# DLRM tower kernel: reordered pick matmuls and table loads, tile-0 evacuation moved to the Vector engine, and layer 2's ReLU split over two engines and two PSUM tensors

A Trainium2 kernel in raw Bass, reviewed for correctness before it was run.

## The reference

~~~python
import numpy as np
import jax
import jax.numpy as jnp
def _softmax(x, axis=-1):
    return jax.nn.softmax(x, axis=axis)
def _gelu(x):
    return jax.nn.gelu(x, approximate=True)
def _silu(x):
    return jax.nn.silu(x)
def _sigmoid(x):
    return jax.nn.sigmoid(x)
def _layernorm(x, axis=-1, eps=1e-05):
    m = jnp.mean(x, axis=axis, keepdims=True)
    v = jnp.var(x, axis=axis, keepdims=True)
    return (x - m) / jnp.sqrt(v + eps)
def _scatter_add(tgt, idx, src, axis=0):
    return tgt.at[idx].add(src)
def _segment_sum(src, seg, n):
    return jax.ops.segment_sum(src, seg, n)
kernel_name = 'mk_dlrm_tower_d1_rec_r8_bf24d7'
def setup_inputs(seed: int=0):
    np.random.seed(seed)
    _w = jnp.asarray
    def _rec_inputs():
        import jax
        import jax.numpy as jnp
        _tk = jax.random.key(seed)
        ids = jnp.stack([jax.random.randint(jax.random.fold_in(_tk, 200 + f), (512,), 0, v, jnp.int32) for f, v in enumerate([1000, 12500, 1250, 1250, 1250, 1250, 1000, 12500, 1000, 1250, 1000, 1000, 12500, 125000, 12500, 1000, 12500, 1000, 12500, 12500, 1000, 1000, 12500, 1000, 1000, 1250])], axis=1)
        tbl_0 = 0.05 * jax.random.normal(jax.random.fold_in(_tk, 500 + 0), (1000, 128), jnp.float32)
        tbl_1 = 0.05 * jax.random.normal(jax.random.fold_in(_tk, 500 + 1), (12500, 128), jnp.float32)
        tbl_2 = 0.05 * jax.random.normal(jax.random.fold_in(_tk, 500 + 2), (1250, 128), jnp.float32)
        tbl_3 = 0.05 * jax.random.normal(jax.random.fold_in(_tk, 500 + 3), (1250, 128), jnp.float32)
        tbl_4 = 0.05 * jax.random.normal(jax.random.fold_in(_tk, 500 + 4), (1250, 128), jnp.float32)
        tbl_5 = 0.05 * jax.random.normal(jax.random.fold_in(_tk, 500 + 5), (1250, 128), jnp.float32)
        tbl_6 = 0.05 * jax.random.normal(jax.random.fold_in(_tk, 500 + 6), (1000, 128), jnp.float32)
        tbl_7 = 0.05 * jax.random.normal(jax.random.fold_in(_tk, 500 + 7), (12500, 128), jnp.float32)
        tbl_8 = 0.05 * jax.random.normal(jax.random.fold_in(_tk, 500 + 8), (1000, 128), jnp.float32)
        tbl_9 = 0.05 * jax.random.normal(jax.random.fold_in(_tk, 500 + 9), (1250, 128), jnp.float32)
        tbl_10 = 0.05 * jax.random.normal(jax.random.fold_in(_tk, 500 + 10), (1000, 128), jnp.float32)
        tbl_11 = 0.05 * jax.random.normal(jax.random.fold_in(_tk, 500 + 11), (1000, 128), jnp.float32)
        tbl_12 = 0.05 * jax.random.normal(jax.random.fold_in(_tk, 500 + 12), (12500, 128), jnp.float32)
        tbl_13 = 0.05 * jax.random.normal(jax.random.fold_in(_tk, 500 + 13), (125000, 128), jnp.float32)
        tbl_14 = 0.05 * jax.random.normal(jax.random.fold_in(_tk, 500 + 14), (12500, 128), jnp.float32)
        tbl_15 = 0.05 * jax.random.normal(jax.random.fold_in(_tk, 500 + 15), (1000, 128), jnp.float32)
        tbl_16 = 0.05 * jax.random.normal(jax.random.fold_in(_tk, 500 + 16), (12500, 128), jnp.float32)
        tbl_17 = 0.05 * jax.random.normal(jax.random.fold_in(_tk, 500 + 17), (1000, 128), jnp.float32)
        tbl_18 = 0.05 * jax.random.normal(jax.random.fold_in(_tk, 500 + 18), (12500, 128), jnp.float32)
        tbl_19 = 0.05 * jax.random.normal(jax.random.fold_in(_tk, 500 + 19), (12500, 128), jnp.float32)
        tbl_20 = 0.05 * jax.random.normal(jax.random.fold_in(_tk, 500 + 20), (1000, 128), jnp.float32)
        tbl_21 = 0.05 * jax.random.normal(jax.random.fold_in(_tk, 500 + 21), (1000, 128), jnp.float32)
        tbl_22 = 0.05 * jax.random.normal(jax.random.fold_in(_tk, 500 + 22), (12500, 128), jnp.float32)
        tbl_23 = 0.05 * jax.random.normal(jax.random.fold_in(_tk, 500 + 23), (1000, 128), jnp.float32)
        tbl_24 = 0.05 * jax.random.normal(jax.random.fold_in(_tk, 500 + 24), (1000, 128), jnp.float32)
        tbl_25 = 0.05 * jax.random.normal(jax.random.fold_in(_tk, 500 + 25), (1250, 128), jnp.float32)
        _rk = jax.random.fold_in(_tk, 7)
        r_dense_features = -0.000520686 + 1.00062 * jax.random.normal(jax.random.fold_in(_rk, 101), (512, 128), jnp.float32)
        W_top1 = 0.0405887 * jax.random.normal(jax.random.fold_in(_tk, 801), (607, 512), jnp.float32)
        W_top2 = 0.0441942 * jax.random.normal(jax.random.fold_in(_tk, 802), (512, 256), jnp.float32)
        W_top3 = 0.0625 * jax.random.normal(jax.random.fold_in(_tk, 803), (256, 1), jnp.float32)
        b_top1 = jnp.zeros((512,), jnp.float32)
        b_top2 = jnp.zeros((256,), jnp.float32)
        return (r_dense_features, ids, tbl_0, tbl_1, tbl_2, tbl_3, tbl_4, tbl_5, tbl_6, tbl_7, tbl_8, tbl_9, tbl_10, tbl_11, tbl_12, tbl_13, tbl_14, tbl_15, tbl_16, tbl_17, tbl_18, tbl_19, tbl_20, tbl_21, tbl_22, tbl_23, tbl_24, tbl_25, W_top1, b_top1, W_top2, b_top2, W_top3)
    r_dense_features, ids, tbl_0, tbl_1, tbl_2, tbl_3, tbl_4, tbl_5, tbl_6, tbl_7, tbl_8, tbl_9, tbl_10, tbl_11, tbl_12, tbl_13, tbl_14, tbl_15, tbl_16, tbl_17, tbl_18, tbl_19, tbl_20, tbl_21, tbl_22, tbl_23, tbl_24, tbl_25, W_top1, b_top1, W_top2, b_top2, W_top3 = _rec_inputs()
    def _L0_rec_setup():
        import jax, jax.numpy as jnp
        import numpy as np
        NUM_SPARSE = 26
        EMBED_DIM = 128
        BATCH = 2048
        key = jax.random.key(seed)
        k1, k2 = jax.random.split(key)
        dense_features = jax.random.normal(k1, (BATCH, EMBED_DIM), dtype=jnp.float32)
        sparse_features = jax.random.normal(k2, (BATCH, NUM_SPARSE, EMBED_DIM), dtype=jnp.float32)
        return {'dense_features': dense_features, 'sparse_features': sparse_features}
    _L0_rec_all = _L0_rec_setup()
    _L0_rec_in = {k: v for k, v in _L0_rec_all.items() if k in ()}
    del _L0_rec_all
    return {'r_dense_features': r_dense_features, 'ids': ids, 'tbl_0': tbl_0, 'tbl_1': tbl_1, 'tbl_2': tbl_2, 'tbl_3': tbl_3, 'tbl_4': tbl_4, 'tbl_5': tbl_5, 'tbl_6': tbl_6, 'tbl_7': tbl_7, 'tbl_8': tbl_8, 'tbl_9': tbl_9, 'tbl_10': tbl_10, 'tbl_11': tbl_11, 'tbl_12': tbl_12, 'tbl_13': tbl_13, 'tbl_14': tbl_14, 'tbl_15': tbl_15, 'tbl_16': tbl_16, 'tbl_17': tbl_17, 'tbl_18': tbl_18, 'tbl_19': tbl_19, 'tbl_20': tbl_20, 'tbl_21': tbl_21, 'tbl_22': tbl_22, 'tbl_23': tbl_23, 'tbl_24': tbl_24, 'tbl_25': tbl_25, 'W_top1': W_top1, 'b_top1': b_top1, 'W_top2': W_top2, 'b_top2': b_top2, 'W_top3': W_top3}
def reference(r_dense_features, ids, tbl_0, tbl_1, tbl_2, tbl_3, tbl_4, tbl_5, tbl_6, tbl_7, tbl_8, tbl_9, tbl_10, tbl_11, tbl_12, tbl_13, tbl_14, tbl_15, tbl_16, tbl_17, tbl_18, tbl_19, tbl_20, tbl_21, tbl_22, tbl_23, tbl_24, tbl_25, W_top1, b_top1, W_top2, b_top2, W_top3):
    import jax
    import jax.numpy as jnp
    def _L0_rec_ref(dense_features, sparse_features):
        import jax, jax.numpy as jnp
        import numpy as np
        NUM_SPARSE = 26
        EMBED_DIM = 128
        BATCH = 2048
        F = NUM_SPARSE + 1
        combined = jnp.concatenate([dense_features[:, None, :], sparse_features], axis=1)
        interactions = jnp.einsum('bfd,bgd->bfg', combined, combined)
        iu, ju = jnp.triu_indices(F, k=1)
        interactions_flat = interactions[:, iu, ju]
        return jnp.concatenate([dense_features, interactions_flat], axis=1)
    e = jnp.stack([tbl_0[ids[:, 0]], tbl_1[ids[:, 1]], tbl_2[ids[:, 2]], tbl_3[ids[:, 3]], tbl_4[ids[:, 4]], tbl_5[ids[:, 5]], tbl_6[ids[:, 6]], tbl_7[ids[:, 7]], tbl_8[ids[:, 8]], tbl_9[ids[:, 9]], tbl_10[ids[:, 10]], tbl_11[ids[:, 11]], tbl_12[ids[:, 12]], tbl_13[ids[:, 13]], tbl_14[ids[:, 14]], tbl_15[ids[:, 15]], tbl_16[ids[:, 16]], tbl_17[ids[:, 17]], tbl_18[ids[:, 18]], tbl_19[ids[:, 19]], tbl_20[ids[:, 20]], tbl_21[ids[:, 21]], tbl_22[ids[:, 22]], tbl_23[ids[:, 23]], tbl_24[ids[:, 24]], tbl_25[ids[:, 25]]], axis=1)
    z = _L0_rec_ref(r_dense_features, e)
    z = z.reshape(z.shape[0], -1)
    h = jnp.concatenate([z, r_dense_features], axis=1)
    h = jnp.maximum(h @ W_top1 + b_top1, 0.0)
    h = jnp.maximum(h @ W_top2 + b_top2, 0.0)
    y = h @ W_top3
    return y
_drawn_inputs = setup_inputs
def setup_inputs(seed=0):
    import zlib
    import numpy as np
    out = dict(_drawn_inputs(seed))
    spreads = {'b_top1': (0.0, 0.1), 'b_top2': (0.0, 0.1)}
    factors = {}
    for name, (base, spread) in spreads.items():
        noise = np.random.default_rng([zlib.crc32(name.encode()), seed]).standard_normal(out[name].shape)
        drawn = base * np.exp(spread * noise) if base else spread * noise
        out[name] = jnp.asarray(drawn.astype(out[name].dtype))
    for name, factor in factors.items():
        out[name] = (out[name] * factor).astype(out[name].dtype)
    return out
~~~

## The kernel before

This version passed the check below.

~~~python
from contextlib import ExitStack
import concourse.bass as bass
from concourse import mybir
F32 = mybir.dt.float32
F32R = mybir.dt.float32r
I32 = mybir.dt.int32
ALU = mybir.AluOpType
ACT = mybir.ActivationFunctionType
P = 128
QUAD = 32
QUADS = P // QUAD
BLOCKS = 2
SLOTS_PER_BANK = 4
T_BANKS = 2
PICK_CHUNKS = 8
DVE_CHUNKS = 6
MAX_PICKED = 9
def dlrm_tower(nc, dense, ids, pick_ids, pick_tables, tables, w_pairs, w_dense, b1, w2, b2, w3, out):
    B, D = dense.shape
    NG = len(tables)
    NP, V, _ = pick_tables.shape
    PV = V // PICK_CHUNKS
    SLOTS = 1 + NG
    NF = SLOTS + NP
    ND = (NF - 1) // 2
    NW = NF + ND
    KP, KC, H1 = w_pairs.shape
    FC = NF // KC
    H2 = w2.shape[1]
    N1, N2 = H1 // P, H2 // P
    NH = N1 // 2
    TILES = B // P
    QUARTETS = [list(range(s, min(s + SLOTS_PER_BANK, SLOTS))) for s in range(0, SLOTS, SLOTS_PER_BANK)]
    NQ = len(QUARTETS)
    RUN = P // QUADS // BLOCKS
    LAST = 2 - NP % 2
    NL = NP - LAST
    assert D == P and B == 512 and NF % 2 == 1 and NF <= QUAD and KP == FC * ND and RUN * QUAD == 512
    assert V % PICK_CHUNKS == 0 and PV <= P and NL >= 4 and TILES == 4 and N1 % 2 == 0 and N2 == 2
    gram_dram = [nc.dram_tensor(f"gram_dram{i}", (NF, NW, P), F32, kind="Internal").ap() for i in range(2)]
    with ExitStack() as ctx:
        def sb(name, shape, dt=F32):
            return ctx.enter_context(nc.sbuf_tensor(name, shape, dt))
        def psum(name, shape):
            return ctx.enter_context(nc.psum_tensor(name, shape, F32))
        def sem(name):
            return ctx.enter_context(nc.semaphore(name))
        table = [sb(f"table{i}", [PV, PICK_CHUNKS, D]) for i in range(2)]
        table_hi = [sb(f"table_hi{i}", [PV, PICK_CHUNKS, D], F32R) for i in range(2)]
        table_lo = [sb(f"table_lo{i}", [PV, PICK_CHUNKS, D], F32R) for i in range(2)]
        wanted = [sb(f"wanted{i}", [PV, B], I32) for i in range(2)]
        row_number = sb("row_number", [PV, PICK_CHUNKS])
        distance = sb("distance", [PV, PICK_CHUNKS - DVE_CHUNKS, B])
        row_negated = sb("row_negated", [PV, PICK_CHUNKS])
        onehot = [sb(f"onehot{i}", [PV, PICK_CHUNKS, B], F32R) for i in range(2)]
        picked_t = sb("picked_t", [P, NP, B])
        ids_sb = sb("ids_sb", [P, TILES, NG], I32)
        rows = [sb(f"rows{i}", [P, SLOTS, D]) for i in range(2)]
        identity = sb("identity", [P, P])
        feat_t = [sb(f"feat_t{i}", [P, P, QUAD]) for i in range(2)]
        dense_t = sb("dense_t", [P, TILES, P])
        gram = [sb(f"gram{i}", [NF, NF, P]) for i in range(2)]
        pairs = [sb(f"pairs{i}", [KP, KC, P]) for i in range(2)]
        w_pairs_sb = sb("w_pairs_sb", [KP, KC, H1])
        w_dense_sb = sb("w_dense_sb", [P, 2, H1])
        w_dense_sum = sb("w_dense_sum", [P, H1])
        w2_sb = sb("w2_sb", [P, N1, H2])
        w3_sb = sb("w3_sb", [P, N2])
        b1_sb = sb("b1_sb", [P, N1])
        b2_sb = sb("b2_sb", [P, N2])
        h1 = [sb(f"h1_{i}", [P, N1, P]) for i in range(2)]
        h2 = [sb(f"h2_{i}", [P, N2, P]) for i in range(2)]
        y_all = sb("y_all", [1, B])
        transposed_ps = [psum(f"transposed_ps{i}", [P, SLOTS_PER_BANK, P]) for i in range(T_BANKS)]
        gram_ps = [psum(f"gram_ps{k}", [P, 512]) for k in range(BLOCKS)]
        h1_ps = [psum(f"h1_ps{i}", [P, B]) for i in range(2)]
        h2_ps = [psum(f"h2_ps{i}", [P, N2 + 1, P]) for i in range(2)]
        picked_ps = h1_ps
        table_loaded = [sem(f"table_loaded{i}") for i in range(2)]
        wanted_loaded = [sem(f"wanted_loaded{i}") for i in range(2)]
        row_number_made = sem("row_number_made")
        hi_made = sem("hi_made")
        lo_made = sem("lo_made")
        onehot_made_dve = sem("onehot_made_dve")
        row_negated_made = sem("row_negated_made")
        distance_made = sem("distance_made")
        onehot_made_act = sem("onehot_made_act")
        picked = sem("picked")
        picked_copied = sem("picked_copied")
        picked_placed = sem("picked_placed")
        ids_loaded = sem("ids_loaded")
        dense_loaded = [sem(f"dense_loaded{i}") for i in range(2)]
        weights_loaded = sem("weights_loaded")
        identity_zeroed = sem("identity_zeroed")
        identity_made = sem("identity_made")
        gathered = [[sem(f"gathered{i}_{f}") for f in range(NG)] for i in range(2)]
        transposed = sem("transposed")
        evacuated = sem("evacuated")
        pads_zeroed = sem("pads_zeroed")
        weights_summed = sem("weights_summed")
        dense_t_made = sem("dense_t_made")
        gram_done = sem("gram_done")
        gram_copied_act = sem("gram_copied_act")
        gram_copied_dve = sem("gram_copied_dve")
        gram_written = [sem(f"gram_written{i}") for i in range(2)]
        repeats_written = [sem(f"repeats_written{i}") for i in range(2)]
        pairs_read = [[sem(f"pairs_read{i}_{c}") for c in range(KC)] for i in range(2)]
        layer1_done = [sem(f"layer1_done{half}") for half in range(2)]
        layer2_done = sem("layer2_done")
        layer3_done = sem("layer3_done")
        h1_made_act = sem("h1_made_act")
        h1_made_dve = sem("h1_made_dve")
        h2_made = sem("h2_made")
        y_made = sem("y_made")
        out_written = sem("out_written")
        def wait_after_first(engine, semaphore, count):
            if not isinstance(count, int) or count > 0:
                engine.wait_ge(semaphore, count)
        def gram_from(k, j):
            return gram_ps[k][QUAD * j:QUAD * j + NF, :].rearrange("f (r g) -> f g r", g=QUAD)[:, 0:NF, :]
        def gram_to(t, k, j):
            return gram[t % 2][:, :, QUAD * j + RUN * k:QUAD * j + RUN * (k + 1)]
        block = ctx.enter_context(nc.Block())
        N_WEIGHT_DMAS = 6
        @block.sync
        def _(sp):
            def load_table(kk, i):
                k = 2 * kk + i
                wait_after_first(sp, lo_made, k - 1)
                wait_after_first(sp, onehot_made_act, k - 1)
                sp.dma_start(wanted[i][:], pick_ids[bass.ds(k, 1), :].to_broadcast([PV, B])).then_inc(wanted_loaded[i], 16)
                sp.dma_start(table[i][:], pick_tables[bass.ds(k, 1), :, :].rearrange(
                    "o (p c) d -> p (o c) d", c=PICK_CHUNKS)).then_inc(table_loaded[i], 16)
            def load_dense(t):
                if t > 1:
                    sp.wait_ge(transposed, NQ * (t - 2) + 1)
                sp.dma_start(rows[t % 2][:, 0, :], dense[t * P:(t + 1) * P, :]).then_inc(dense_loaded[t % 2], 16)
            sp.dma_start(ids_sb[:], ids.rearrange("(t p) f -> p t f", p=P)).then_inc(ids_loaded, 16)
            load_table(0, 1)
            load_dense(0)
            load_dense(1)
            with sp.Fori(1, NP // 2) as kk:
                load_table(kk, 0)
                load_table(kk, 1)
            if NP % 2:
                load_table(NP // 2, 0)
            sp.dma_start(w_pairs_sb[:], w_pairs).then_inc(weights_loaded, 16)
            sp.dma_start(w_dense_sb[:], w_dense).then_inc(weights_loaded, 16)
            sp.dma_start(w2_sb[:], w2.rearrange("(c p) n -> p c n", p=P)).then_inc(weights_loaded, 16)
            sp.dma_start(w3_sb[:], w3).then_inc(weights_loaded, 16)
            sp.dma_start(b1_sb[:], b1).then_inc(weights_loaded, 16)
            sp.dma_start(b2_sb[:], b2).then_inc(weights_loaded, 16)
            for t in range(TILES):
                i = t % 2
                if t + 2 < TILES:
                    load_dense(t + 2)
                sp.wait_ge(gram_copied_act, BLOCKS * (t + 1))
                sp.wait_ge(gram_copied_dve, BLOCKS * (t + 1))
                sp.dma_start(gram_dram[i][:, 0:NF, :], gram[i][:, :, :]).then_inc(gram_written[i], 16)
                sp.wait_ge(gram_written[i], 16 * (t // 2 + 1))
                sp.wait_ge(repeats_written[i], 16 * (t // 2 + 1))
                for c in range(KC):
                    src = bass.AP(tensor=gram_dram[i].tensor, offset=gram_dram[i].offset + (c * FC * (NW + 1) + 1) * P,
                                  ap=[[(NW + 1) * P, FC], [P, ND], [1, P]])
                    sp.dma_start(pairs[i][:, c, :], src).then_inc(pairs_read[i][c], 16)
            sp.wait_ge(y_made, TILES)
            sp.dma_start(out, y_all[:]).then_inc(out_written, 16)
            sp.wait_ge(out_written, 16)
        @block.gpsimd
        def _(pool):
            pool.iota(row_number[:], [[1, PICK_CHUNKS]], base=0, channel_multiplier=PICK_CHUNKS,
                      allow_small_or_imprecise_dtypes=True).then_inc(row_number_made, 1)
            pool.memset(identity[:], 0.0).then_inc(identity_zeroed, 1)
            pool.wait_ge(identity_zeroed, 1)
            pool.affine_select(out=identity[:], in_=identity[:], compare_op=ALU.not_equal, fill=1.0, base=0,
                               pattern=[[-1, P]], channel_multiplier=1).then_inc(identity_made, 1)
            pool.wait_ge(ids_loaded, 16)
            for t in range(TILES):
                for f in range(NG):
                    q = (f + 1) // SLOTS_PER_BANK
                    if t > 1 and (f == 0 or (f + 1) % SLOTS_PER_BANK == 0):
                        pool.wait_ge(transposed, NQ * (t - 2) + q + 1)
                    pool.indirect_dma_start(
                        rows[t % 2][:, f + 1, :], None, tables[f],
                        bass.IndirectOffsetOnAxis(ap=ids_sb[:, t, f:f + 1], axis=0)).then_inc(gathered[t % 2][f], 16)
        @block.tensor
        def _(pe):
            def pick(kk, i):
                k = 2 * kk + i
                wait_after_first(pe, picked_copied, k - 1)
                pe.wait_ge(hi_made, k + 1)
                for c in range(PICK_CHUNKS):
                    if c < DVE_CHUNKS:
                        pe.wait_ge(onehot_made_dve, DVE_CHUNKS * k + c + 1)
                    elif c == DVE_CHUNKS:
                        pe.wait_ge(onehot_made_act, k + 1)
                    nc.tensor.matmul(picked_ps[i][:], table_hi[i][:, c, :], onehot[i][:, c, :], start=c == 0, stop=False)
                pe.wait_ge(lo_made, k + 1)
                for c in range(PICK_CHUNKS):
                    last = nc.tensor.matmul(picked_ps[i][:], table_lo[i][:, c, :], onehot[i][:, c, :],
                                            start=False, stop=c == PICK_CHUNKS - 1)
                last.then_inc(picked, 1)
            def transpose_quartet(t, q):
                m = NQ * t + q
                if m >= T_BANKS:
                    pe.wait_ge(evacuated, m - T_BANKS + 1)
                for n, slot in enumerate(QUARTETS[q]):
                    if slot == 0:
                        pe.wait_ge(dense_loaded[t % 2], 16 * (t // 2 + 1))
                    else:
                        pe.wait_ge(gathered[t % 2][slot - 1], 16 * (t // 2 + 1))
                    last = nc.tensor.transpose(transposed_ps[m % T_BANKS][:, n, :], rows[t % 2][:, slot, :], identity[:])
                last.then_inc(transposed, 1)
            def gram_products(t, k):
                if k == 0:
                    pe.wait_ge(evacuated, NQ * (t + 1))
                    pe.wait_ge(picked_placed, t + 2)
                if t > 0:
                    pe.wait_ge(gram_copied_act, BLOCKS * (t - 1) + k + 1)
                    pe.wait_ge(gram_copied_dve, BLOCKS * (t - 1) + k + 1)
                for r in range(RUN):
                    for j in range(QUADS):
                        sample = QUAD * j + RUN * k + r
                        last = nc.tensor.matmul(
                            gram_ps[k][QUAD * j:QUAD * (j + 1), r * QUAD:(r + 1) * QUAD],
                            feat_t[t % 2][:, sample, :], feat_t[t % 2][:, sample, :],
                            start=True, stop=True, tile_position=(0, QUAD * j))
                last.then_inc(gram_done, 1)
            def layer1_dense(t):
                if t > 0:
                    pe.wait_ge(h1_made_act, NH * t)
                    pe.wait_ge(h1_made_dve, NH * t)
                pe.wait_ge(dense_t_made, t + 1)
                for n in range(N1):
                    half, m = divmod(n, NH)
                    nc.tensor.matmul(h1_ps[half][:, m * P:(m + 1) * P], w_dense_sum[:, n * P:(n + 1) * P],
                                     dense_t[:, t, :], start=m == 0, stop=False, skip_group_check=True)
            def layer1_pairs(t):
                for c in range(KC):
                    pe.wait_ge(pairs_read[t % 2][c], 16 * (t // 2 + 1))
                    for n in range(N1):
                        half, m = divmod(n, NH)
                        last = nc.tensor.matmul(h1_ps[half][:, m * P:(m + 1) * P], w_pairs_sb[:, c, n * P:(n + 1) * P],
                                                pairs[t % 2][:, c, :], start=False, stop=c == KC - 1, skip_group_check=True)
                        if c == KC - 1 and m == NH - 1:
                            last.then_inc(layer1_done[half], 1)
            def layer2(t):
                if t > 1:
                    pe.wait_ge(y_made, t - 1)
                for n in range(N1):
                    half, m = divmod(n, NH)
                    pe.wait_ge(h1_made_dve if half else h1_made_act, NH * t + m + 1)
                    for m in range(N2):
                        last = nc.tensor.matmul(h2_ps[t % 2][:, m, :], w2_sb[:, n, m * P:(m + 1) * P], h1[t % 2][:, n, :],
                                                start=n == 0 and m == 0, stop=n == N1 - 1, skip_group_check=True)
                last.then_inc(layer2_done, 1)
            def layer3(t):
                pe.wait_ge(h2_made, t + 1)
                for m in range(N2):
                    last = nc.tensor.matmul(h2_ps[t % 2][0:1, N2, :], w3_sb[:, m:m + 1], h2[t % 2][:, m, :],
                                            start=m == 0, stop=m == N2 - 1)
                last.then_inc(layer3_done, 1)
            pick(0, 0)
            pick(0, 1)
            with pe.Fori(1, NL // 2) as kk:
                pick(kk, 0)
                pick(kk, 1)
            pe.wait_ge(identity_made, 1)
            for q in range(NQ):
                transpose_quartet(0, q)
            for i in range(LAST):
                pick(NL // 2, i)
            transpose_quartet(1, 0)
            transpose_quartet(1, 1)
            pe.wait_ge(pads_zeroed, 2)
            gram_products(0, 0)
            transpose_quartet(1, 2)
            transpose_quartet(1, 3)
            gram_products(0, 1)
            transpose_quartet(1, 4)
            transpose_quartet(2, 0)
            gram_products(1, 0)
            transpose_quartet(2, 1)
            transpose_quartet(2, 2)
            gram_products(1, 1)
            transpose_quartet(2, 3)
            pe.wait_ge(weights_loaded, 16 * N_WEIGHT_DMAS)
            pe.wait_ge(weights_summed, 1)
            layer1_dense(0)
            layer1_pairs(0)
            transpose_quartet(2, 4)
            layer2(0)
            gram_products(2, 0)
            layer3(0)
            transpose_quartet(3, 0)
            transpose_quartet(3, 1)
            gram_products(2, 1)
            transpose_quartet(3, 2)
            layer1_dense(1)
            layer1_pairs(1)
            transpose_quartet(3, 3)
            transpose_quartet(3, 4)
            layer2(1)
            gram_products(3, 0)
            gram_products(3, 1)
            layer1_dense(2)
            layer1_pairs(2)
            layer3(1)
            layer2(2)
            layer1_dense(3)
            layer3(2)
            layer1_pairs(3)
            layer2(3)
            layer3(3)
        @block.vector
        def _(dve):
            def prepare_pick(kk, i):
                k = 2 * kk + i
                wait_after_first(dve, picked, k - 1)
                dve.wait_ge(wanted_loaded[i], 16 * (kk + 1))
                for c in range(DVE_CHUNKS):
                    dve.tensor_scalar(onehot[i][:, c, :], wanted[i][:], row_number[:, c:c + 1], None,
                                      ALU.is_equal).then_inc(onehot_made_dve, 1)
                dve.wait_ge(hi_made, k + 1)
                dve.tensor_tensor(table_lo[i][:], table[i][:], table_hi[i][:].bitcast(F32), ALU.subtract).then_inc(lo_made, 1)
            def place_picked(t, first, end):
                dve.tensor_copy(feat_t[t % 2][:, :, SLOTS + first:SLOTS + end].rearrange("d s f -> d f s"),
                                picked_t[:, first:end, t * P:(t + 1) * P]).then_inc(picked_placed, 1)
            def free_features(t):
                dve.wait_ge(gram_done, BLOCKS * (t - 1))
                dve.wait_ge(dense_t_made, t - 1)
            def copy_dense(t):
                dve.wait_ge(evacuated, NQ * t + 1)
                dve.tensor_copy(dense_t[:, t, :], feat_t[t % 2][:, :, 0]).then_inc(dense_t_made, 1)
            def evacuate(t, q):
                m, slots = NQ * t + q, QUARTETS[q]
                dve.wait_ge(transposed, m + 1)
                dve.tensor_copy(feat_t[t % 2][:, :, slots[0]:slots[-1] + 1].rearrange("d s f -> d f s"),
                                transposed_ps[m % T_BANKS][:, 0:len(slots), :]).then_inc(evacuated, 1)
            def copy_gram(t, k):
                dve.wait_ge(gram_done, BLOCKS * t + k + 1)
                for j in range(QUADS // 2, QUADS):
                    last = dve.tensor_copy(gram_to(t, k, j), gram_from(k, j))
                last.then_inc(gram_copied_dve, 1)
            def relu1(t):
                dve.wait_ge(layer1_done[1], t + 1)
                for n in range(NH, N1):
                    dve.tensor_scalar(h1[t % 2][:, n, :], h1_ps[1][:, (n - NH) * P:(n - NH + 1) * P],
                                      b1_sb[:, n:n + 1], 0.0, ALU.add, ALU.max).then_inc(h1_made_dve, 1)
            for i in range(2):
                dve.memset(feat_t[i][:, :, NF:QUAD], 0.0).then_inc(pads_zeroed, 1)
            dve.wait_ge(row_number_made, 1)
            prepare_pick(0, 0)
            prepare_pick(0, 1)
            with dve.Fori(1, NP // 2) as kk:
                prepare_pick(kk, 0)
                prepare_pick(kk, 1)
            if NP % 2:
                prepare_pick(NP // 2, 0)
            copy_dense(0)
            dve.wait_ge(picked_copied, NL)
            place_picked(0, 0, NL)
            dve.wait_ge(picked_copied, NP)
            place_picked(0, NL, NP)
            place_picked(1, 0, NP)
            dve.wait_ge(weights_loaded, 16 * N_WEIGHT_DMAS)
            dve.tensor_tensor(w_dense_sum[:], w_dense_sb[:, 0, :], w_dense_sb[:, 1, :], ALU.add).then_inc(weights_summed, 1)
            evacuate(1, 0)
            evacuate(1, 1)
            copy_gram(0, 0)
            evacuate(1, 2)
            evacuate(1, 3)
            copy_gram(0, 1)
            evacuate(1, 4)
            copy_dense(1)
            free_features(2)
            evacuate(2, 0)
            place_picked(2, 0, NP)
            copy_gram(1, 0)
            evacuate(2, 1)
            evacuate(2, 2)
            copy_gram(1, 1)
            evacuate(2, 3)
            relu1(0)
            evacuate(2, 4)
            copy_dense(2)
            free_features(3)
            place_picked(3, 0, NP)
            copy_gram(2, 0)
            evacuate(3, 0)
            evacuate(3, 1)
            copy_gram(2, 1)
            evacuate(3, 2)
            relu1(1)
            evacuate(3, 3)
            evacuate(3, 4)
            copy_dense(3)
            copy_gram(3, 0)
            copy_gram(3, 1)
            relu1(2)
            relu1(3)
        @block.scalar
        def _(act):
            def high_part(kk, i):
                act.wait_ge(table_loaded[i], 16 * (kk + 1))
                nc.scalar.copy(table_hi[i][:], table[i][:]).then_inc(hi_made, 1)
            def make_onehot(kk, i):
                k = 2 * kk + i
                wait_after_first(act, onehot_made_act, k)
                act.wait_ge(wanted_loaded[i], 16 * (kk + 1))
                for c in range(DVE_CHUNKS, PICK_CHUNKS):
                    last = nc.scalar.activation(distance[:, c - DVE_CHUNKS, :], wanted[i][:], ACT.Abs, bias=row_negated[:, c:c + 1])
                last.then_inc(distance_made, 1)
                act.wait_ge(distance_made, k + 1)
                nc.scalar.activation(onehot[i][:, DVE_CHUNKS:, :], distance[:], ACT.Relu, bias=1.0,
                                     scale=-1.0).then_inc(onehot_made_act, 1)
            def copy_picked(k, i):
                act.wait_ge(picked, k + 1)
                nc.scalar.copy(picked_t[:, bass.ds(k, 1), :], picked_ps[i][:]).then_inc(picked_copied, 1)
            def copy_gram(t, k):
                act.wait_ge(gram_done, BLOCKS * t + k + 1)
                for j in range(QUADS // 2):
                    last = nc.scalar.copy(gram_to(t, k, j), gram_from(k, j))
                last.then_inc(gram_copied_act, 1)
            def write_repeats(t):
                act.wait_ge(gram_copied_act, BLOCKS * (t + 1))
                act.wait_ge(gram_copied_dve, BLOCKS * (t + 1))
                act.dma_start(gram_dram[t % 2][:, NF:NW, :], gram[t % 2][:, 0:ND, :]).then_inc(repeats_written[t % 2], 16)
            def relu1(t):
                act.wait_ge(layer1_done[0], t + 1)
                for n in range(NH):
                    nc.scalar.activation(h1[t % 2][:, n, :], h1_ps[0][:, n * P:(n + 1) * P], ACT.Relu,
                                         bias=b1_sb[:, n:n + 1]).then_inc(h1_made_act, 1)
            def relu2(t):
                act.wait_ge(layer2_done, t + 1)
                for m in range(N2):
                    last = nc.scalar.activation(h2[t % 2][:, m, :], h2_ps[t % 2][:, m, :], ACT.Relu, bias=b2_sb[:, m:m + 1])
                last.then_inc(h2_made, 1)
            def copy_y(t):
                act.wait_ge(layer3_done, t + 1)
                nc.scalar.copy(y_all[:, t * P:(t + 1) * P], h2_ps[t % 2][0:1, N2, :]).then_inc(y_made, 1)
            act.dma_start(wanted[0][:], pick_ids[0:1, :].to_broadcast([PV, B])).then_inc(wanted_loaded[0], 16)
            act.dma_start(table[0][:], pick_tables[0].rearrange("(p c) d -> p c d", c=PICK_CHUNKS)).then_inc(table_loaded[0], 16)
            act.wait_ge(row_number_made, 1)
            nc.scalar.activation(row_negated[:], row_number[:], ACT.Copy,
                                 scale=-1.0).then_inc(row_negated_made, 1)
            act.wait_ge(row_negated_made, 1)
            high_part(0, 0)
            make_onehot(0, 0)
            high_part(0, 1)
            make_onehot(0, 1)
            with act.Fori(0, NL // 2 - 1) as kk:
                for i in range(2):
                    copy_picked(2 * kk + i, i)
                    high_part(kk + 1, i)
                    make_onehot(kk + 1, i)
            copy_picked(NL - 2, 0)
            high_part(NL // 2, 0)
            make_onehot(NL // 2, 0)
            for q, slots in enumerate(QUARTETS):
                act.wait_ge(transposed, q + 1)
                nc.scalar.copy(feat_t[0][:, :, slots[0]:slots[-1] + 1].rearrange("d s f -> d f s"),
                               transposed_ps[q % T_BANKS][:, 0:len(slots), :]).then_inc(evacuated, 1)
            copy_picked(NL - 1, 1)
            if LAST == 2:
                high_part(NL // 2, 1)
                make_onehot(NL // 2, 1)
            for i in range(LAST):
                copy_picked(NL + i, i)
            act.wait_ge(weights_loaded, 16 * N_WEIGHT_DMAS)
            for t in range(2):
                for k in range(BLOCKS):
                    copy_gram(t, k)
                write_repeats(t)
            relu1(0)
            relu2(0)
            copy_gram(2, 0)
            copy_y(0)
            copy_gram(2, 1)
            write_repeats(2)
            relu1(1)
            relu2(1)
            for k in range(BLOCKS):
                copy_gram(3, k)
            write_repeats(3)
            relu1(2)
            copy_y(1)
            relu2(2)
            copy_y(2)
            relu1(3)
            relu2(3)
            copy_y(3)
def kernel(**inputs):
    import numpy as np
    import concourse.bacc as bacc
    from concourse.bass_utils import run_bass_kernel_spmd
    ids = np.asarray(inputs["ids"])
    dense = np.ascontiguousarray(inputs["r_dense_features"])
    B, NS = ids.shape
    D = dense.shape[1]
    NF = NS + 1
    ND = (NF - 1) // 2
    KC = 3
    tables = [np.asarray(inputs[f"tbl_{n}"]) for n in range(NS)]
    picked = [n for n in range(NS) if tables[n].shape[0] == 1000][:MAX_PICKED]
    gathered = [n for n in range(NS) if n not in picked]
    feature = np.array([0] + [n + 1 for n in gathered + picked])
    first, second = np.triu_indices(NF, k=1)
    row_of = np.zeros((NF, NF), np.int64)
    row_of[first, second] = row_of[second, first] = D + np.arange(len(first))
    f = np.arange(NF)[:, None]
    order = row_of[feature[f], feature[(f + 1 + np.arange(ND)[None, :]) % NF]].reshape(KC, -1)
    w1 = np.asarray(inputs["W_top1"])
    arrays = {
        "dense": dense,
        "ids": np.ascontiguousarray(ids[:, gathered]),
        "pick_ids": np.ascontiguousarray(ids[:, picked].T),
        "pick_tables": np.stack([tables[n] for n in picked]),
        "w_pairs": np.ascontiguousarray(w1[order].transpose(1, 0, 2)),
        "w_dense": np.ascontiguousarray(np.stack([w1[:D], w1[D + len(first):]], axis=1)),
        "b1": np.ascontiguousarray(np.asarray(inputs["b_top1"]).reshape(-1, P).T),
        "w2": np.ascontiguousarray(inputs["W_top2"]),
        "b2": np.ascontiguousarray(np.asarray(inputs["b_top2"]).reshape(-1, P).T),
        "w3": np.ascontiguousarray(np.asarray(inputs["W_top3"]).reshape(-1, P).T),
    }
    for n in gathered:
        arrays[f"tbl_{n}"] = np.ascontiguousarray(tables[n])
    nc = bacc.Bacc("TRN2", target_bir_lowering=False, num_devices=1)
    ap = {n: nc.dram_tensor(n, a.shape, mybir.dt.from_np(a.dtype), kind="ExternalInput").ap()
          for n, a in arrays.items()}
    out = nc.dram_tensor("out", (1, B), F32, kind="ExternalOutput").ap()
    dlrm_tower(nc, ap["dense"], ap["ids"], ap["pick_ids"], ap["pick_tables"], [ap[f"tbl_{n}"] for n in gathered],
               ap["w_pairs"], ap["w_dense"], ap["b1"], ap["w2"], ap["b2"], ap["w3"], out)
    result = run_bass_kernel_spmd(nc, [arrays], core_ids=[0])
    return result.results[0]["out"].reshape(B, 1)
~~~

## The change

The change shortens waits at the two ends of the kernel. Table loads start as soon as the previous low part is made. The pick matmuls take the Vector engine's six one-hot chunks first and the Scalar engine's two last, and tile 0's transposes overlap the last pick, with the Vector engine evacuating them. In the tail, the two halves of layer 2 get a PSUM tensor each, so that the Scalar and Vector engines can each apply the ReLU to one half while the Tensor engine goes on. Layer 3 and its copy move earlier to match.

~~~diff
--- before.py
+++ after.py
@@ -32,12 +32,11 @@
     TILES = B // P
     QUARTETS = [list(range(s, min(s + SLOTS_PER_BANK, SLOTS))) for s in range(0, SLOTS, SLOTS_PER_BANK)]
     NQ = len(QUARTETS)
     RUN = P // QUADS // BLOCKS
-    LAST = 2 - NP % 2
-    NL = NP - LAST
     assert D == P and B == 512 and NF % 2 == 1 and NF <= QUAD and KP == FC * ND and RUN * QUAD == 512
-    assert V % PICK_CHUNKS == 0 and PV <= P and NL >= 4 and TILES == 4 and N1 % 2 == 0 and N2 == 2
+    assert V % PICK_CHUNKS == 0 and PV <= P and NP % 2 == 1 and NP >= 5
+    assert TILES == 4 and NQ == 5 and N1 % 2 == 0 and N2 == 2
     gram_dram = [nc.dram_tensor(f"gram_dram{i}", (NF, NW, P), F32, kind="Internal").ap() for i in range(2)]
     with ExitStack() as ctx:
         def sb(name, shape, dt=F32):
             return ctx.enter_context(nc.sbuf_tensor(name, shape, dt))
@@ -73,9 +72,9 @@
         y_all = sb("y_all", [1, B])
         transposed_ps = [psum(f"transposed_ps{i}", [P, SLOTS_PER_BANK, P]) for i in range(T_BANKS)]
         gram_ps = [psum(f"gram_ps{k}", [P, 512]) for k in range(BLOCKS)]
         h1_ps = [psum(f"h1_ps{i}", [P, B]) for i in range(2)]
-        h2_ps = [psum(f"h2_ps{i}", [P, N2 + 1, P]) for i in range(2)]
+        h2_ps = [psum(f"h2_ps{i}", [P, 2, P]) for i in range(2)]
         picked_ps = h1_ps
         table_loaded = [sem(f"table_loaded{i}") for i in range(2)]
         wanted_loaded = [sem(f"wanted_loaded{i}") for i in range(2)]
         row_number_made = sem("row_number_made")
@@ -105,13 +104,14 @@
         gram_written = [sem(f"gram_written{i}") for i in range(2)]
         repeats_written = [sem(f"repeats_written{i}") for i in range(2)]
         pairs_read = [[sem(f"pairs_read{i}_{c}") for c in range(KC)] for i in range(2)]
         layer1_done = [sem(f"layer1_done{half}") for half in range(2)]
-        layer2_done = sem("layer2_done")
+        layer2_done = [sem(f"layer2_done{half}") for half in range(2)]
         layer3_done = sem("layer3_done")
         h1_made_act = sem("h1_made_act")
         h1_made_dve = sem("h1_made_dve")
-        h2_made = sem("h2_made")
+        h2_made_act = sem("h2_made_act")
+        h2_made_dve = sem("h2_made_dve")
         y_made = sem("y_made")
         out_written = sem("out_written")
         def wait_after_first(engine, semaphore, count):
             if not isinstance(count, int) or count > 0:
@@ -126,12 +126,12 @@
         def _(sp):
             def load_table(kk, i):
                 k = 2 * kk + i
                 wait_after_first(sp, lo_made, k - 1)
+                sp.dma_start(table[i][:], pick_tables[bass.ds(k, 1), :, :].rearrange(
+                    "o (p c) d -> p (o c) d", c=PICK_CHUNKS)).then_inc(table_loaded[i], 16)
                 wait_after_first(sp, onehot_made_act, k - 1)
                 sp.dma_start(wanted[i][:], pick_ids[bass.ds(k, 1), :].to_broadcast([PV, B])).then_inc(wanted_loaded[i], 16)
-                sp.dma_start(table[i][:], pick_tables[bass.ds(k, 1), :, :].rearrange(
-                    "o (p c) d -> p (o c) d", c=PICK_CHUNKS)).then_inc(table_loaded[i], 16)
             def load_dense(t):
                 if t > 1:
                     sp.wait_ge(transposed, NQ * (t - 2) + 1)
                 sp.dma_start(rows[t % 2][:, 0, :], dense[t * P:(t + 1) * P, :]).then_inc(dense_loaded[t % 2], 16)
@@ -141,10 +141,9 @@
             load_dense(1)
             with sp.Fori(1, NP // 2) as kk:
                 load_table(kk, 0)
                 load_table(kk, 1)
-            if NP % 2:
-                load_table(NP // 2, 0)
+            load_table(NP // 2, 0)
             sp.dma_start(w_pairs_sb[:], w_pairs).then_inc(weights_loaded, 16)
             sp.dma_start(w_dense_sb[:], w_dense).then_inc(weights_loaded, 16)
             sp.dma_start(w2_sb[:], w2.rearrange("(c p) n -> p c n", p=P)).then_inc(weights_loaded, 16)
             sp.dma_start(w3_sb[:], w3).then_inc(weights_loaded, 16)
@@ -184,23 +183,28 @@
                         rows[t % 2][:, f + 1, :], None, tables[f],
                         bass.IndirectOffsetOnAxis(ap=ids_sb[:, t, f:f + 1], axis=0)).then_inc(gathered[t % 2][f], 16)
         @block.tensor
         def _(pe):
-            def pick(kk, i):
+            def pick_chunks(i, part, chunks):
+                for c in chunks:
+                    last = nc.tensor.matmul(picked_ps[i][:], part[i][:, c, :], onehot[i][:, c, :],
+                                            start=part is table_hi and c == 0,
+                                            stop=part is table_lo and c == PICK_CHUNKS - 1)
+                return last
+            def pick_begin(kk, i):
                 k = 2 * kk + i
                 wait_after_first(pe, picked_copied, k - 1)
                 pe.wait_ge(hi_made, k + 1)
-                for c in range(PICK_CHUNKS):
-                    if c < DVE_CHUNKS:
-                        pe.wait_ge(onehot_made_dve, DVE_CHUNKS * k + c + 1)
-                    elif c == DVE_CHUNKS:
-                        pe.wait_ge(onehot_made_act, k + 1)
-                    nc.tensor.matmul(picked_ps[i][:], table_hi[i][:, c, :], onehot[i][:, c, :], start=c == 0, stop=False)
+                for c in range(DVE_CHUNKS):
+                    pe.wait_ge(onehot_made_dve, DVE_CHUNKS * k + c + 1)
+                    pick_chunks(i, table_hi, [c])
+            def pick_end(kk, i):
+                k = 2 * kk + i
                 pe.wait_ge(lo_made, k + 1)
-                for c in range(PICK_CHUNKS):
-                    last = nc.tensor.matmul(picked_ps[i][:], table_lo[i][:, c, :], onehot[i][:, c, :],
-                                            start=False, stop=c == PICK_CHUNKS - 1)
-                last.then_inc(picked, 1)
+                pick_chunks(i, table_lo, range(DVE_CHUNKS))
+                pe.wait_ge(onehot_made_act, k + 1)
+                pick_chunks(i, table_hi, range(DVE_CHUNKS, PICK_CHUNKS))
+                pick_chunks(i, table_lo, range(DVE_CHUNKS, PICK_CHUNKS)).then_inc(picked, 1)
             def transpose_quartet(t, q):
                 m = NQ * t + q
                 if m >= T_BANKS:
                     pe.wait_ge(evacuated, m - T_BANKS + 1)
@@ -244,33 +248,40 @@
                                                 pairs[t % 2][:, c, :], start=False, stop=c == KC - 1, skip_group_check=True)
                         if c == KC - 1 and m == NH - 1:
                             last.then_inc(layer1_done[half], 1)
             def layer2(t):
-                if t > 1:
-                    pe.wait_ge(y_made, t - 1)
-                for n in range(N1):
-                    half, m = divmod(n, NH)
-                    pe.wait_ge(h1_made_dve if half else h1_made_act, NH * t + m + 1)
-                    for m in range(N2):
-                        last = nc.tensor.matmul(h2_ps[t % 2][:, m, :], w2_sb[:, n, m * P:(m + 1) * P], h1[t % 2][:, n, :],
-                                                start=n == 0 and m == 0, stop=n == N1 - 1, skip_group_check=True)
-                last.then_inc(layer2_done, 1)
+                if t > 0:
+                    pe.wait_ge(y_made, t)
+                    pe.wait_ge(h2_made_dve, t)
+                for m in range(N2):
+                    for n in range(N1):
+                        if m == 0:
+                            half, mm = divmod(n, NH)
+                            pe.wait_ge(h1_made_dve if half else h1_made_act, NH * t + mm + 1)
+                        last = nc.tensor.matmul(h2_ps[m][:, 0, :], w2_sb[:, n, m * P:(m + 1) * P], h1[t % 2][:, n, :],
+                                                start=n == 0, stop=n == N1 - 1)
+                    last.then_inc(layer2_done[m], 1)
             def layer3(t):
-                pe.wait_ge(h2_made, t + 1)
                 for m in range(N2):
-                    last = nc.tensor.matmul(h2_ps[t % 2][0:1, N2, :], w3_sb[:, m:m + 1], h2[t % 2][:, m, :],
+                    pe.wait_ge(h2_made_dve if m else h2_made_act, t + 1)
+                    last = nc.tensor.matmul(h2_ps[0][0:1, 1, :], w3_sb[:, m:m + 1], h2[t % 2][:, m, :],
                                             start=m == 0, stop=m == N2 - 1)
                 last.then_inc(layer3_done, 1)
-            pick(0, 0)
-            pick(0, 1)
-            with pe.Fori(1, NL // 2) as kk:
-                pick(kk, 0)
-                pick(kk, 1)
+            for i in range(2):
+                pick_begin(0, i)
+                pick_end(0, i)
+            with pe.Fori(1, NP // 2) as kk:
+                for i in range(2):
+                    pick_begin(kk, i)
+                    pick_end(kk, i)
             pe.wait_ge(identity_made, 1)
-            for q in range(NQ):
-                transpose_quartet(0, q)
-            for i in range(LAST):
-                pick(NL // 2, i)
+            transpose_quartet(0, 0)
+            transpose_quartet(0, 1)
+            pick_begin(NP // 2, 0)
+            transpose_quartet(0, 2)
+            transpose_quartet(0, 3)
+            pick_end(NP // 2, 0)
+            transpose_quartet(0, 4)
             transpose_quartet(1, 0)
             transpose_quartet(1, 1)
             pe.wait_ge(pads_zeroed, 2)
             gram_products(0, 0)
@@ -302,11 +313,11 @@
             transpose_quartet(3, 4)
             layer2(1)
             gram_products(3, 0)
             gram_products(3, 1)
+            layer3(1)
             layer1_dense(2)
             layer1_pairs(2)
-            layer3(1)
             layer2(2)
             layer1_dense(3)
             layer3(2)
             layer1_pairs(3)
@@ -346,28 +357,36 @@
                 dve.wait_ge(layer1_done[1], t + 1)
                 for n in range(NH, N1):
                     dve.tensor_scalar(h1[t % 2][:, n, :], h1_ps[1][:, (n - NH) * P:(n - NH + 1) * P],
                                       b1_sb[:, n:n + 1], 0.0, ALU.add, ALU.max).then_inc(h1_made_dve, 1)
+            def relu2(t):
+                dve.wait_ge(layer2_done[1], t + 1)
+                dve.tensor_scalar(h2[t % 2][:, 1, :], h2_ps[1][:, 0, :], b2_sb[:, 1:2], 0.0,
+                                  ALU.add, ALU.max).then_inc(h2_made_dve, 1)
             for i in range(2):
                 dve.memset(feat_t[i][:, :, NF:QUAD], 0.0).then_inc(pads_zeroed, 1)
             dve.wait_ge(row_number_made, 1)
             prepare_pick(0, 0)
             prepare_pick(0, 1)
             with dve.Fori(1, NP // 2) as kk:
                 prepare_pick(kk, 0)
                 prepare_pick(kk, 1)
-            if NP % 2:
-                prepare_pick(NP // 2, 0)
+            prepare_pick(NP // 2, 0)
+            evacuate(0, 0)
+            evacuate(0, 1)
             copy_dense(0)
-            dve.wait_ge(picked_copied, NL)
-            place_picked(0, 0, NL)
+            evacuate(0, 2)
+            evacuate(0, 3)
+            dve.wait_ge(picked_copied, NP - 1)
+            place_picked(0, 0, NP - 1)
+            evacuate(0, 4)
             dve.wait_ge(picked_copied, NP)
-            place_picked(0, NL, NP)
+            place_picked(0, NP - 1, NP)
+            evacuate(1, 0)
+            evacuate(1, 1)
             place_picked(1, 0, NP)
             dve.wait_ge(weights_loaded, 16 * N_WEIGHT_DMAS)
             dve.tensor_tensor(w_dense_sum[:], w_dense_sb[:, 0, :], w_dense_sb[:, 1, :], ALU.add).then_inc(weights_summed, 1)
-            evacuate(1, 0)
-            evacuate(1, 1)
             copy_gram(0, 0)
             evacuate(1, 2)
             evacuate(1, 3)
             copy_gram(0, 1)
@@ -383,8 +402,9 @@
             evacuate(2, 3)
             relu1(0)
             evacuate(2, 4)
             copy_dense(2)
+            relu2(0)
             free_features(3)
             place_picked(3, 0, NP)
             copy_gram(2, 0)
             evacuate(3, 0)
@@ -393,13 +413,16 @@
             evacuate(3, 2)
             relu1(1)
             evacuate(3, 3)
             evacuate(3, 4)
+            relu2(1)
             copy_dense(3)
             copy_gram(3, 0)
             copy_gram(3, 1)
             relu1(2)
+            relu2(2)
             relu1(3)
+            relu2(3)
         @block.scalar
         def _(act):
             def high_part(kk, i):
                 act.wait_ge(table_loaded[i], 16 * (kk + 1))
@@ -431,15 +454,13 @@
                 for n in range(NH):
                     nc.scalar.activation(h1[t % 2][:, n, :], h1_ps[0][:, n * P:(n + 1) * P], ACT.Relu,
                                          bias=b1_sb[:, n:n + 1]).then_inc(h1_made_act, 1)
             def relu2(t):
-                act.wait_ge(layer2_done, t + 1)
-                for m in range(N2):
-                    last = nc.scalar.activation(h2[t % 2][:, m, :], h2_ps[t % 2][:, m, :], ACT.Relu, bias=b2_sb[:, m:m + 1])
-                last.then_inc(h2_made, 1)
+                act.wait_ge(layer2_done[0], t + 1)
+                nc.scalar.activation(h2[t % 2][:, 0, :], h2_ps[0][:, 0, :], ACT.Relu, bias=b2_sb[:, 0:1]).then_inc(h2_made_act, 1)
             def copy_y(t):
                 act.wait_ge(layer3_done, t + 1)
-                nc.scalar.copy(y_all[:, t * P:(t + 1) * P], h2_ps[t % 2][0:1, N2, :]).then_inc(y_made, 1)
+                nc.scalar.copy(y_all[:, t * P:(t + 1) * P], h2_ps[0][0:1, 1, :]).then_inc(y_made, 1)
             act.dma_start(wanted[0][:], pick_ids[0:1, :].to_broadcast([PV, B])).then_inc(wanted_loaded[0], 16)
             act.dma_start(table[0][:], pick_tables[0].rearrange("(p c) d -> p c d", c=PICK_CHUNKS)).then_inc(table_loaded[0], 16)
             act.wait_ge(row_number_made, 1)
             nc.scalar.activation(row_negated[:], row_number[:], ACT.Copy,
@@ -448,26 +469,18 @@
             high_part(0, 0)
             make_onehot(0, 0)
             high_part(0, 1)
             make_onehot(0, 1)
-            with act.Fori(0, NL // 2 - 1) as kk:
+            with act.Fori(0, NP // 2 - 1) as kk:
                 for i in range(2):
                     copy_picked(2 * kk + i, i)
                     high_part(kk + 1, i)
                     make_onehot(kk + 1, i)
-            copy_picked(NL - 2, 0)
-            high_part(NL // 2, 0)
-            make_onehot(NL // 2, 0)
-            for q, slots in enumerate(QUARTETS):
-                act.wait_ge(transposed, q + 1)
-                nc.scalar.copy(feat_t[0][:, :, slots[0]:slots[-1] + 1].rearrange("d s f -> d f s"),
-                               transposed_ps[q % T_BANKS][:, 0:len(slots), :]).then_inc(evacuated, 1)
-            copy_picked(NL - 1, 1)
-            if LAST == 2:
-                high_part(NL // 2, 1)
-                make_onehot(NL // 2, 1)
-            for i in range(LAST):
-                copy_picked(NL + i, i)
+            copy_picked(NP - 3, 0)
+            high_part(NP // 2, 0)
+            make_onehot(NP // 2, 0)
+            copy_picked(NP - 2, 1)
+            copy_picked(NP - 1, 0)
             act.wait_ge(weights_loaded, 16 * N_WEIGHT_DMAS)
             for t in range(2):
                 for k in range(BLOCKS):
                     copy_gram(t, k)
@@ -482,10 +495,10 @@
             relu2(1)
             for k in range(BLOCKS):
                 copy_gram(3, k)
             write_repeats(3)
+            copy_y(1)
             relu1(2)
-            copy_y(1)
             relu2(2)
             copy_y(2)
             relu1(3)
             relu2(3)
~~~

## The check

The check is the build for the chip, then a run in the instruction-level simulator with its race detector on. The run must end, and the outputs must be finite and agree with the reference within bounds. The ways it can end:

A. it passes
B. a data race: two accesses to the same memory (SBUF, PSUM or DRAM) that nothing orders, a PSUM bank conflict among them
C. a semaphore race: a wait that different increments can meet, or an increment or clear that is not ordered with a wait and can change what the wait sees
D. deadlock or hang: instructions wait on each other for ever, whether the build finds the cycle, the simulator stops, or the run times out
E. NaN or inf turns up in an output or on the way
F. wrong values: finite, but they differ from the reference by more than the check allows
G. a read of memory that was never written or still holds another tile's data, or an access out of bounds
H. the build refuses the kernel: no space, an operand or instruction that the hardware rules do not allow, or a check of the builder such as low-precision accumulation
I. the chip stops the program with an error

## The review, before the run

Real sizes: NP=9, NG=17, SLOTS=18, NQ=5, NF=27, N1=4, N2=2, NH=2, four tiles.

**Earlier table load.** `load_table` now issues the `table[i]` DMA after `wait_after_first(sp, lo_made, k - 1)` alone. The readers of pick k-2's table are `high_part` (ACT) and the `table_lo` subtraction (DVE). DVE waits for `hi_made` before it subtracts, so `lo_made` covers both. `wanted[i]` still waits for `lo_made` and `onehot_made_act`. Loads on index 0 are k=0,2,4,6,8, which gives the 80 that `16 * (kk + 1)` asks for at kk=4. Safe.

**Pick order.** The only start is hi chunk 0 and the only stop is lo chunk 7. `pick_end` waits for `lo_made` and `onehot_made_act` before use, and `hi_made` was awaited in `pick_begin`. A one-hot column selects one row, so the new summation order adds only zeros. `picked_ps[0]` stays open across `transpose_quartet(0, 2)` and `(0, 3)`, which write the `transposed_ps` banks.

**Last pick against tile 0.** `pick_begin(4, 0)` needs `picked_copied` 7, `hi_made` 9 and `onehot_made_dve` 54. ACT supplies `hi_made` 9 after `copy_picked(6, 0)`. DVE's `prepare_pick(4, 0)` needs `picked` 7 only.
- Quartets 2, 3 and 4 need `evacuated` 1, 2 and 3, and DVE evacuates in the same order as PE transposes.
- DVE's `picked_copied` 8 comes from `copy_picked(7, 1)`, which needs `picked` 8, finished in PE's loop. The wait for 9 comes after `evacuate(0, 4)`, and PE issues quartet 4 after `pick_end`. No cycle.
- `picked_placed` is still 2, 3, 4, 5 for tiles 0 to 3, which matches `t + 2`.
- `copy_dense(0)` reads what DVE wrote, behind `evacuated` 1.
- `layer1_dense(0)` reuses `picked_ps`; `picked_placed` 2 implies `picked_copied` 9.

**Layer 2 and 3 buffers.**
- `h2_ps[0]` slot 0: PE writes, ACT reads after `layer2_done[0]`. The next `layer2` waits for `y_made` ≥ t, and `layer3` already waited for `h2_made_act`.
- `h2_ps[0]` slot 1: written by `layer3` after `h2_made_act`, read by `copy_y`, freed by `y_made`.
- `h2_ps[1]`: DVE reads after `layer2_done[1]`; PE writes again after `h2_made_dve` ≥ t.
- `h2[t % 2]`: `layer3(0)` precedes `layer2(2)` and `layer3(1)` precedes `layer2(3)` on PE, so both ReLU halves write after the last reader.
- Each group starts at n=0 and stops at n=3 and the groups are sequential, so dropping `skip_group_check` is sound.

**Tail deadlock.** `layer2(1)` needs `y_made` 1, and ACT runs `copy_y(0)` before `relu1(1)`. DVE's `relu2(0)` sits after `evacuate(2, 4)` and needs `layer2(0)`, which PE issues before `gram_products(2, 0)`. DVE's `relu2(1)` sits after `evacuate(3, 4)`, whose transposes precede `layer2(1)`. `layer2(2)` needs `y_made` 2: ACT's `copy_y(1)` now precedes `relu1(2)`, and PE's `layer3(1)` precedes `layer1_dense(2)`. With the old ACT/PE order this would still resolve, so nothing is marginal. `layer2(3)` needs `y_made` 3, and `copy_y(2)` depends on `layer3(2)`, which comes earlier on PE.

**Unchanged reuse.** `gram`, `pairs`, `h1` and `rows` keep their orderings, because gram, layer 1 and transpose order on PE is kept. No `NL`, `LAST` or old `h2_made` reference remains. DVE's `relu2` has the same operand form as its `relu1`, and `b2_sb` is covered by the earlier `weights_loaded` wait.

**Least trust: where `h2_ps` lands.** Each tensor shrank from 1.5 KiB to 1 KiB per partition. If both shared a bank, PE's m=1 matmuls would meet ACT's read of m=0; the Trainium skill's page "PSUM — Partial Sum Buffer" calls two engines in one bank and quadrant a collision even at different addresses.

The earlier version gives evidence. Packed byte by byte, its `h2_ps[1]` would have started at 13.5 KiB, with slot 1 in the next bank. There `layer2(3)`, which set start only for m=0, would have accumulated on tile 1's sums in quadrants 1 to 3. It passed, so tensors are not packed freely. Rounding each to a bank is the likely rule, and the eight tensors then fill the eight banks. A rule that only avoids straddling remains possible.

Chances: A 0.87, B 0.07, C 0.01, D 0.02, E 0.003, F 0.01, G 0.005, H 0.01, I 0.002.

Forecast: A

## The result

The version passed the check.

## Why

**Pick accumulation.** `start=part is table_hi and c == 0` is true once per pick, in `pick_begin`. `stop` is true once, at low chunk 7. The group in `picked_ps[i]` therefore stays open until the last matmul of `pick_end`, and for the last pick across `transpose_quartet(0, 2)` and `(0, 3)`, which write other PSUM tensors.

Each one-hot column has one nonzero row. Its high product still comes before its low product, so the new order only adds zeros elsewhere. Had the test been `c == 0` alone, on the chip low chunk 0 would have cleared the written-bits and replaced six chunks of high part (not run).

**Table loads.** `wait_after_first(sp, lo_made, k - 1)` covers both readers of pick k-2's `table[i]`. DVE reads it for the subtraction, and DVE first waits for `hi_made`, which follows ACT's read. `wanted[i]` still has `wait_after_first(sp, onehot_made_act, k - 1)` in front of it. Moving that DMA up as well would have let it overwrite ids that ACT's Abs was still reading (not run).

**Last pick against tile 0.** In PE's order, quartets 0 and 1, `pick_begin`, quartets 2 and 3 come before `pick_end`. Quartets 2 and 3 need `evacuated` 1 and 2. DVE runs `prepare_pick(NP // 2, 0)`, then `evacuate(0, 0)` and `evacuate(0, 1)`, and only later waits for `picked_copied`.

Two moves would have hung it (not run).
- With `dve.wait_ge(picked_copied, NP)` before `evacuate(0, 1)`, DVE waits for `pick_end`, which stands behind quartet 3 on PE. Quartet 3 waits for that evacuation.
- With `evacuate(0, 2)` before `prepare_pick(NP // 2, 0)`, DVE waits for a transpose that stands behind `pick_begin`. `pick_begin` needs one-hots DVE has not yet made.

**Layer 2 and 3 reuse.** The old kernel alternated `h2_ps` by tile, so `y_made` ≥ t-1 sufficed. Now every tile uses the same pair, and `pe.wait_ge(y_made, t)` keeps `layer2(t)` off `h2_ps[0]` until `copy_y(t-1)` has read it.

The wait on `h2_made_dve` repeats an order that `layer3(t-1)` already gives, since that layer waits for the same count earlier on PE. `layer3` itself waits for `h2_made_act` before its first write into `h2_ps[0]`, so ACT's ReLU has finished with slot 0.

The tighter wait makes one more point of PE order matter: `layer3(1)` stands before `layer2(2)`. Put after it, `layer2(2)` would wait for `y_made` 2, `copy_y(1)` for `layer3_done` 2, and `layer3(1)` would stand behind `layer2(2)` (not run).

**PSUM placement.** Nothing orders ACT's read of `h2_ps[0]` against PE's writes of `h2_ps[1]` for m=1, nor DVE's read of `h2_ps[1]` against layer 3's first matmul. Both are harmless only in separate banks. The check counts bank conflicts as races and this version passed, which agrees with one bank per tensor: six full-bank tensors and two of 1 KiB fill eight banks.

**Not settled.** No address is printed, so the placement is inferred. Nor is it shown which of the overlapping waits could be dropped, or whether the change saves time.

## On a chip

No run on a chip is shown. The Trainium skill's page "PSUM — Partial Sum Buffer" says the hardware does not arbitrate when two engines meet in one bank and quadrant, so the unordered pairs on `h2_ps[0]` and `h2_ps[1]` need the separate banks that the simulator pass suggests but does not print. That reading rests on the skill page and the code.

## The review in hindsight

The forecast was right. What decided it was following each new wait to its producer in engine order, above all for the last pick against tile 0 and for `layer2(t)` on `y_made`. The place it trusted least, the bank of each `h2_ps`, was well chosen, since the code leaves those accesses unordered. It used the earlier pass to exclude byte packing and kept the no-straddle rule open, which fits 0.07 on B.

Two statements are loose. "DVE's `prepare_pick(4, 0)` needs `picked` 7 only" leaves out `wanted_loaded[0]` 80 and `hi_made` 9. Both are met, because SP's last `load_table` needs `lo_made` 7 and `onehot_made_act` 7 and ACT makes that high part after `copy_picked(NP - 3, 0)`, but a cycle check should list every wait.

"With the old ACT/PE order this would still resolve, so nothing is marginal" holds for that one order. Placing `layer3(1)` after `layer2(2)` would close a cycle, so `layer3(t-1)` standing before `layer2(t)` on PE is now a condition for the kernel to end.

## What to carry to other kernels

When a PSUM buffer changes from alternating by tile to one used by every tile, recount each reuse wait and check that the release it needs does not stand behind the waiter on the same engine. When PSUM tensors shrink or are split so that engines can work in parallel, ask which bank each one gets: accesses of two engines left unordered are safe only in different banks or quadrants. When an accumulation group is cut into pieces, check that the first matmul issued, and no later one, starts it (where several groups share a bank and quadrant, the first matmul issued there) and that nothing else starts a group in that bank and quadrant while it is open.
